# A change to a kernel

A Trainium2 kernel in raw Bass. Each change is traced through the code before it is run; then its result is given, and at the end why.

## The inputs

From the reference program:

~~~python
kernel_name = 'mk_macaron_d2_jaxref_r8_ab7d76'
~~~

The reference program's inputs, by name, type and shape:

~~~text
L0_attn_x: float32 [4, 1024, 256]
L0_attn_Wq: float32 [256, 256]
L0_attn_bq: float32 [256]
L0_attn_Wk: float32 [256, 256]
L0_attn_bk: float32 [256]
L0_attn_Wv: float32 [256, 256]
L0_attn_bv: float32 [256]
L0_attn_Wo: float32 [256, 256]
L0_attn_bo: float32 [256]
L0_ffn_w_router: float32 [256, 16]
L0_ffn_we1: float32 [16, 256, 128]
L0_ffn_we3: float32 [16, 256, 128]
L0_ffn_we2: float32 [16, 128, 256]
L0_ffn_ws1: float32 [256, 512]
L0_ffn_ws3: float32 [256, 512]
L0_ffn_ws2: float32 [512, 256]
L1_attn_Wq: float32 [256, 256]
L1_attn_Wk: float32 [256, 256]
L1_attn_Wv: float32 [256, 256]
L1_attn_Wp: float32 [256, 256]
L1_ffn_lut: float32 [16]
L1_ffn_gate_idx: int32 [688, 256]
L1_ffn_up_idx: int32 [688, 256]
L1_ffn_down_idx: int32 [256, 688]
~~~

## The kernel

This version passes the check below. Parts that the changes do not touch are left out, as marked.

~~~python
import concourse.bass as bass
from concourse import mybir
from contextlib import ExitStack
import itertools
ALU = mybir.AluOpType
ACT = mybir.ActivationFunctionType
AX = mybir.AxisListType
F32 = mybir.dt.float32
F32R = mybir.dt.float32r
BF16 = mybir.dt.bfloat16
I32 = mybir.dt.int32
P = 128
TOK = 4096
D = 256
KD = D // P
TILE = 512
SUB = TILE // P
TILES = TOK // TILE
E = 16
TOP_K = 4
# ... lines 21 to 41 left out
HEADS = 16
# ... lines 43 to 45 left out
QT = SEQ // P
VW = 32
BIG = -1e30
QUAD = P // VW
QUADS = HEADS // QUAD
SPLIT = 3
LOWEST = -3e38
# ... lines 53 to 58 stand in the diff
    for t in range(TILES):
        ahead = [("x", t + 1, 0), ("x", t + 1, 1)] if t + 1 < TILES else []
        behind = [("y", t - 1, 0), ("y", t - 1, 1)] if t > 0 else []
# ... lines 62 to 78 stand in the diff
                dve.wait_ge(add_step, (TOP_K - 1) * u + 2 * (k - 1) + s + 1)
            row = xs[:, s, :]
            last = dve.scalar_tensor_tensor(out=row, in0=y_sb[:, (u + s) % ring, k, :], scalar=cw_at[:, u + s, k:k + 1], in1=row,
                                            op0=ALU.mult, op1=ALU.add)
            last.then_inc(add_step if k < TOP_K - 1 else y_used, 1)
def project_phase(nc, name, before, x_in, w_qkv, b_qkv, q_dram, k_dram, v_sb, stack0, first_loaded, consts, combine=None, lookup=None):
    ident, eps, neg_half, identb = consts["ident"], consts["eps"], consts["neg_half"], consts["identb"]
    biased = b_qkv is not None
    RX = 3
# ... lines 88 to 90 left out
    with ExitStack() as ctx:
        def sb(n, shape, dt=F32):
            return ctx.enter_context(nc.sbuf_tensor(f"{name}_{n}", shape, dt))
        def ps(n, shape, dt=F32):
            return ctx.enter_context(nc.psum_tensor(f"{name}_{n}", shape, dt))
        used = PhaseSemaphores(nc)
        def sem(n):
            return used.new(f"{name}_{n}")
        w_raw = sb("w_raw", [P, 3, KD, D])
        w_hi = sb("w_hi", [P, 3, KD, D], F32R)
        w_lo = sb("w_lo", [P, 3, KD, D], F32R)
        x_sb = sb("x_sb", [P, RX, SUB, D])
        xn = sb("xn", [P, 2, SUB, D])
        stats = sb("stats", [P, SUB, 6])
        moments = sb("moments", [P, SUB, 2])
        minus = sb("minus", [P, SUB])
        var_eps = sb("var_eps", [P, SUB])
        rstd = sb("rstd", [P, 2, SUB])
# ... lines 109 to 135 left out
        xn_ready = sem("xn_ready")
# ... lines 137 to 144 left out
        qk_stored = [sem("qk_stored0"), sem("qk_stored1")]
# ... lines 146 to 152 stand in the diff
            add_step = sem("add_step")
            x_stored = [sem(f"x_stored{r}") for r in range(RX)]
            x_out_v = x_out.rearrange("(t s p) d -> t p s d", p=P, s=SUB)
        if lookup:
            lut, idx, w_dram = lookup
            LUT = lut.shape[0]
            INTER = idx[0].shape[1]
# ... lines 160 to 173 left out
            found = sb("found", [P, 2, TILE])
# ... lines 175 to 199 left out
        with nc.Block() as block:
            @block.sync
            def _(sp):
# ... lines 203 to 247 left out
                for t in range(TILES):
# ... lines 249 to 257 left out
                    for m in range(4):
                        dram = (q_dram, k_dram)[m // 2]
# ... lines 260 to 275 left out
            def _(pool):
                def rstd_of(n):
                    b = n % 2
                    pool.wait_ge(moments_done, n + 1)
                    if n >= 2:
                        pool.wait_ge(xn_ready, n - 1)
                    pool.tensor_tensor(var_eps[:, :], moments[:, :, 1], eps[:, :], ALU.add).then_inc(var_done, 1)
                    pool.wait_ge(var_done, n + 1)
                    pool.tensor_tensor(rstd[:, b, :], var_eps[:, :], neg_half[:, :], ALU.pow).then_inc(rstd_ready, 1)
                    pool.wait_ge(rstd_ready, n + 1)
# ... lines 286 to 302 stand in the diff
                pool.memset(pads[:, :, HD], 1.0).then_inc(ones_ready, 1)
                pool.wait_ge(ones_ready, 2)
            @block.tensor
            def _(pe):
                def chain(out, pairs):
                    for n, (a, b) in enumerate(pairs):
# ... lines 309 to 607 left out
    last = [0] * banks
    units, turns = [], []
    at = use = 0
# ... lines 611 to 617 left out
        at = (at + width) % banks
# ... lines 619 to 635 left out
    for at, ql, kl, count in STACK:
        to = slice(at * HD, (at + count) * HD)
        sp.dma_start(q_to[to, :, :], q_v[ql * HD:(ql + count) * HD, :]).then_inc(loaded, 16)
        sp.dma_start(k_to[to, :, :], k_v[kl * HD:(kl + count) * HD, :]).then_inc(loaded, 16)
def heads_phase(nc, name, before, q_dram, k_dram, v_sb, stack0, first_loaded, o_dram, inv_dram, x_in, x_out, w_o, b_o, consts):
    ident, identb = consts["ident"], consts["identb"]
    R = 3
# ... lines 643 to 645 left out
    S = len(STEPS)
# ... lines 647 to 652 left out
    UNIT_AT, TURN_AT = score_banks(NQ, SB)
# ... lines 654 to 656 left out
    RB, RX, RS = 2, 3, 4
# ... lines 658 to 671 left out
        def sb(n, shape, dt=F32):
            return ctx.enter_context(nc.sbuf_tensor(f"{name}_{n}", shape, dt))
# ... lines 674 to 676 left out
        def sem(n):
            return used.new(f"{name}_{n}")
# ... lines 679 to 688 left out
        w_hi = sb("w_hi", [P, KD, D], F32R)
        w_lo = sb("w_lo", [P, KD, D], F32R)
        b_row = sb("b_row", [P, D])
        x_sb = sb("x_sb", [P, RX, SUB, D])
# ... lines 693 to 1152 left out
def make_constants(nc, ctx):
    def sb(n, shape, dt=F32):
        return ctx.enter_context(nc.sbuf_tensor(n, shape, dt))
# ... lines 1156 to 1160 left out
    made = ctx.enter_context(nc.semaphore("made"))
    with nc.Block() as block:
        @block.gpsimd
        def _(pool):
# ... lines 1165 to 1169 left out
            for m in (ident, identb):
                pool.affine_select(out=m[:, :], in_=m[:, :], compare_op=ALU.not_equal, fill=1.0, base=0,
                                   pattern=[[-1, P]], channel_multiplier=1).then_inc(made, 1)
            pool.wait_ge(made, 2)
    return {"ident": ident, "identb": identb, "eps": eps, "neg_half": neg_half}
def route_phase(nc, name, before, x_in, x_mid, xs_dram, slot_dram, pad_dram, w_router, experts, shared, w_hi, w_lo, rows_at, cw_at, tiles, consts, soft):
    ident, eps, neg_half = consts["ident"], consts["eps"], consts["neg_half"]
    we1, we3, we2 = experts
    ws1, ws3, ws2 = shared
    NC = ws1.shape[1] // P
    HB = 2
    RX = 4
# ... lines 1182 to 1189 left out
    with ExitStack() as ctx:
        def sb(n, shape, dt=F32):
            return ctx.enter_context(nc.sbuf_tensor(f"{name}_{n}", shape, dt))
        def ps(n, shape, dt=F32):
            return ctx.enter_context(nc.psum_tensor(f"{name}_{n}", shape, dt))
        used = PhaseSemaphores(nc)
        def sem(n):
            return used.new(f"{name}_{n}")
        s_hi = sb("s_hi", [P, NC, 3 * D], F32R)
# ... lines 1199 to 1205 stand in the diff
        rstd = sb("rstd", [P, SUB])
# ... lines 1207 to 1215 left out
        logit = sb("logit", [P, SUB, E])
        shifted = sb("shifted", [P, SUB, E])
        row_max = sb("row_max", [P, SUB])
        top_in = sb("top_in", [P, SUB, E + TOP_K])
        top_out = sb("top_out", [P, SUB, E + TOP_K])
        top8 = sb("top8", [P, SUB, 8])
# ... lines 1222 to 1243 stand in the diff
        tiles_upto = w_raw[:, 1, 0:E * E].rearrange("p (e f) -> p e f", e=E)
# ... lines 1245 to 1247 left out
        slot_e = sb("slot_e", [P, 2])
        slot_from = sb("slot_from", [P, 2])
        slot_tile = sb("slot_tile", [P, 2])
        slot_row = sb("slot_row", [P, 2])
        slot_used = sb("slot_used", [P, 2])
        slot_off = sb("slot_off", [P, 2])
        slot_tab = sb("slot_tab", [P, 2, 2], I32)
        g_ps = ps("g_ps", [P, 2, TILE])
        u_ps = ps("u_ps", [P, 2, TILE])
# ... lines 1257 to 1269 left out
        consts_ready = sem("consts_ready")
# ... lines 1271 to 1275 left out
        xn_ready = sem("xn_ready")
# ... lines 1277 to 1283 left out
        chosen_ready = sem("chosen_ready")
# ... lines 1285 to 1290 stand in the diff
        slot_step = sem("slot_step")
# ... lines 1292 to 1294 left out
        slots_ready = sem("slots_ready")
# ... lines 1296 to 1307 left out
        STEPS_A, STEPS_B = 2, 5
# ... lines 1309 to 1322 left out
        with nc.Block() as block:
            @block.sync
            def _(sp):
# ... lines 1326 to 1337 left out
                def store_x(n):
                    sp.wait_ge(t_free, TURN["y", n, 1] + 1)
                    sp.dma_start(x_mid_v[n, :, :, :], x_sb[:, n % RX, :, :]).then_inc(x_stored[n % RX], 16)
                load_x(0)
                sp.dma_start(wr_raw[:, :, :], w_router.rearrange("(k p) e -> p k e", p=P)).then_inc(wr_loaded, 16)
                for c in range(NC):
                    load_w(c)
# ... lines 1345 to 1351 stand in the diff
                        load_w(c)
                    if t > 0:
# ... lines 1354 to 1357 left out
                sp.dma_start(pad_dram, pad_rows[0:1, :]).then_inc(pads_stored, 16)
                sp.wait_ge(pads_stored, 16)
                for e in range(0, E, PADS_READ):
                    if e == 2 * PADS_READ:
                        sp.wait_ge(slots_ready, 1)
                        for c in range(2):
                            some = min(P, SLOTS - c * P)
                            sp.dma_start(slot_dram[:, c * P:c * P + some].rearrange("k p -> p k"), slot_tab[0:some, :, c],
                                         allow_slow_non_contiguous=True).then_inc(slots_stored, 16)
                    _, first = nc.values_load_multi_w_load_instructions(
                        pad_dram[0:1, e:e + PADS_READ], engines=[mybir.EngineType.SP], min_val=0, max_val=SPARE - P,
                        skip_runtime_bounds_check_because="an expert has at most as many rows as there are tokens")
                    for row in first:
                        sp.dma_start(xs_dram[bass.ds(row, P), :], zeros[:, :]).then_inc(padded, 16)
                store_x(TILES - 1)
                sp.wait_ge(slots_stored, 32)
                sp.wait_ge(spare_zeroed, 16)
                for r in range(RX):
                    sp.wait_ge(x_stored[r], 16 * (TILES // RX))
                    sp.wait_ge(scattered[r], SCATTERED * (TILES // RX))
                sp.wait_ge(padded, 16 * E)
            @block.gpsimd
            def _(pool):
                def rstd_of(n):
                    pool.wait_ge(moments_done, n + 1)
                    pool.tensor_tensor(var_eps[:, :], moments[:, :, 1], eps[:, :], ALU.add).then_inc(var_done, 1)
                    pool.wait_ge(var_done, n + 1)
# ... lines 1385 to 1396 stand in the diff
                    last = pool.memset(region_top[:, e:e + 1], POS_TOP - e * REGION)
                last.then_inc(consts_ready, 1)
                for m in range(TOK // P):
                    last = pool.memset(cut_at[:, m:m + 1], float(m * P))
                last.then_inc(consts_ready, 1)
# ... lines 1402 to 1404 left out
                pool.affine_select(out=earlier[:, :], in_=earlier[:, :], compare_op=ALU.is_gt, fill=0.0, base=0,
                                   pattern=[[1, P]], channel_multiplier=-1).then_inc(consts_ready, 1)
                pool.affine_select(out=upto[:, :, :], in_=upto[:, :, :], compare_op=ALU.is_ge, fill=0.0, base=0,
                                   pattern=[[1, E], [-1, E]], channel_multiplier=0).then_inc(consts_ready, 1)
                pool.iota(slot_id[:, :], pattern=[[P, 2]], base=0, channel_multiplier=1,
                          allow_small_or_imprecise_dtypes=True).then_inc(consts_ready, 1)
                pool.iota(pad_base[:, :], pattern=[[REGION, E]], base=0, channel_multiplier=1,
                          allow_small_or_imprecise_dtypes=True).then_inc(consts_ready, 1)
# ... lines 1413 to 1419 left out
            def _(pe):
# ... lines 1421 to 1489 left out
                for t in range(TILES):
                    for c in range(NC):
                        g = t * NC + c
                        gate_up(g)
                        if g >= 2:
# ... lines 1495 to 1501 stand in the diff
                        if c >= 2 and t > 0:
# ... lines 1503 to 1558 left out
            def _(dve):
                def find_moments(n):
# ... lines 1561 to 1567 left out
                    for s in range(SUB):
                        last = dve.bn_aggr(moments[:, s, :], stats[:, s, :])
                    last.then_inc(moments_done, 1)
                def normalise(n):
                    dve.wait_ge(rstd_ready, n + 1)
# ... lines 1573 to 1579 stand in the diff
                    dve.wait_ge(xh_ready, KD * n + kd + 1)
                    dve.tensor_tensor(xT_lo[:, n % 2, kd, :], t_ps[:, :], xT_hi[:, n % 2, kd, :].bitcast(F32), ALU.subtract)\
                       .then_inc(t_free, 1)
                def shift(n):
                    step = (STEPS_A + STEPS_B) * n
# ... lines 1585 to 1592 left out
                def choose(n):
                    step = (STEPS_A + STEPS_B) * n + STEPS_A
# ... lines 1595 to 1608 left out
                    dve.tensor_scalar(chosen[:, b, :, :], top_out[:, :, 0:E], -1.5, None, ALU.is_lt).then_inc(route_step, 1)
                    dve.wait_ge(route_step, step + 5)
                    dve.tensor_tensor(cw_raw[:, :, :], top_in[:, :, 0:E], chosen[:, b, :, :], ALU.mult).then_inc(chosen_ready, 1)
                    dve.tensor_reduce(tile_sum[:, :], chosen[:, b, :, :].rearrange("p s e -> p e s"), AX.X, ALU.add)\
                       .then_inc(cw_ready, 1)
                    dve.wait_ge(chosen_ready, n + 1)
# ... lines 1615 to 1620 stand in the diff
                    dve.wait_ge(rank_full, n + 1)
                    dve.scalar_tensor_tensor(out=left[:, :, :], in0=r_ps[:, P:P + SUB * E].rearrange("p (s e) -> p s e", e=E),
                                             scalar=-1.0, in1=region_top[:, :].unsqueeze(1).to_broadcast([P, SUB, E]),
                                             op0=ALU.mult, op1=ALU.add).then_inc(rank_free, 1)
                    dve.wait_ge(rank_free, n + 1)
                    dve.tensor_tensor(place[:, :, :], left[:, :, :], chosen[:, b, :, :], ALU.mult).then_inc(slot_step, 1)
                    dve.wait_ge(cw_ready, 2 * n + 2)
                    dve.tensor_tensor(carry[:, 1 - b, :], carry[:, b, :], tile_sum[:, :], ALU.add).then_inc(slot_step, 1)
                    dve.wait_ge(slot_step, 5 * n + 1)
                    for s in range(SUB):
                        last = dve.max(place8[:, s, :], place[:, s, :])
                    last.then_inc(slot_step, 1)
                    dve.wait_ge(slot_step, 5 * n + 3)
                    dve.tensor_scalar(rows_at[:, rows, :], place8[:, :, 0:TOP_K], -1.0, POS_TOP, ALU.mult, ALU.add)\
                       .then_inc(rows_ready, 1)
                    dve.tensor_tensor(match[:, :, :, :], place[:, :, :].unsqueeze(2).to_broadcast([P, SUB, TOP_K, E]),
                                      place8[:, :, 0:TOP_K].unsqueeze(3).to_broadcast([P, SUB, TOP_K, E]), ALU.is_equal)\
                       .then_inc(slot_step, 1)
                    dve.wait_ge(slot_step, 5 * n + 4)
                    dve.tensor_tensor(match[:, :, :, :], match[:, :, :, :],
                                      cw[:, b, :, :].unsqueeze(2).to_broadcast([P, SUB, TOP_K, E]), ALU.mult).then_inc(slot_step, 1)
                    dve.wait_ge(slot_step, 5 * n + 5)
                    last = dve.tensor_reduce(cw_at[:, rows, :], match[:, :, :, :], AX.X, ALU.add)
# ... lines 1644 to 1650 left out
                def find_slots():
                    step = 5 * TILES
# ... lines 1653 to 1663 left out
                    dve.wait_ge(slot_step, step + 5)
                    dve.tensor_tensor(ended[:, :, :], slots_end[:, :].unsqueeze(1).to_broadcast(wide),
                                      slot_id[:, :].unsqueeze(2).to_broadcast(wide), ALU.is_le).then_inc(slot_step, 1)
                    dve.wait_ge(slot_step, step + 6)
                    dve.tensor_reduce(slot_e[:, :], ended[:, :, :], AX.X, ALU.add).then_inc(slot_step, 1)
                    dve.tensor_tensor(ended_at[:, :, :], ended[:, :, :], slots_end[:, :].unsqueeze(1).to_broadcast(wide),
                                      ALU.mult).then_inc(slot_step, 1)
                    dve.wait_ge(slot_step, step + 8)
                    dve.tensor_reduce(slot_from[:, :], ended_at[:, :, :], AX.X, ALU.max).then_inc(slot_step, 1)
                    dve.tensor_scalar(slot_used[:, :], slot_e[:, :], E - 0.5, None, ALU.is_lt).then_inc(slot_step, 1)
                    dve.tensor_scalar(slot_tab[:, 0, :], slot_e[:, :], float(E - 1), None, ALU.min).then_inc(slot_step, 1)
                    dve.wait_ge(slot_step, step + 9)
                    dve.tensor_tensor(slot_tile[:, :], slot_id[:, :], slot_from[:, :], ALU.subtract).then_inc(slot_step, 1)
                    dve.wait_ge(slot_step, step + 12)
                    dve.tensor_scalar(slot_off[:, :], slot_e[:, :], float(REGION), float(-SPARE), ALU.mult, ALU.add).then_inc(slot_step, 1)
                    dve.wait_ge(slot_step, step + 13)
                    dve.scalar_tensor_tensor(out=slot_row[:, :], in0=slot_tile[:, :], scalar=float(P), in1=slot_off[:, :],
                                             op0=ALU.mult, op1=ALU.add).then_inc(slot_step, 1)
                    dve.wait_ge(slot_step, step + 14)
                    dve.tensor_tensor(slot_from[:, :], slot_row[:, :], slot_used[:, :], ALU.mult).then_inc(slot_step, 1)
                    dve.wait_ge(slot_step, step + 15)
                    dve.tensor_scalar(slot_tab[:, 1, :], slot_from[:, :], float(SPARE), None, ALU.add).then_inc(slots_ready, 1)
                def product(g):
                    dve.wait_ge(gate_ready, g + 1)
                    dve.wait_ge(u_full, g + 1)
                    if g >= 2:
                        dve.wait_ge(h_ready, g - 1)
                    dve.scalar_tensor_tensor(out=hid[:, g % 2, :], in0=gate[:, g % 2, :], scalar=GAIN_SHARED, in1=u_ps[:, g % 2, :],
                                             op0=ALU.mult, op1=ALU.mult).then_inc(hid_ready, 1)
# ... lines 1693 to 1717 left out
                x_lo(0, 0)
# ... lines 1719 to 1728 stand in the diff
                for c in range(2, NC):
                    split_lo(c)
                for t in range(TILES):
                    for c in range(NC):
# ... lines 1733 to 1747 left out
                            add_y(t - 1, c - 2)
# ... lines 1749 to 1754 stand in the diff
                            split_lo(NC + 2 * t)
# ... lines 1756 to 1759 left out
                copy_y(TILES - 1)
# ... lines 1761 to 1773 stand in the diff
        def ps(n, shape, dt=F32):
            return ctx.enter_context(nc.psum_tensor(f"{name}_{n}", shape, dt))
# ... lines 1776 to 1782 stand in the diff
        hid = sb("hid", [P, RH, P])
# ... lines 1784 to 1793 stand in the diff
        y_ps = ps("y_ps", [P, 2, TILE])
        x_loaded = [sem(f"x_loaded{r}") for r in range(AHEAD)]
# ... lines 1796 to 1802 left out
        hh_ready = sem("hh_ready")
# ... lines 1804 to 1811 stand in the diff
            def _(sp):
                for s in range(SLOTS):
                    if s % BATCHED == 0:
                        _, rows = nc.values_load_multi_w_load_instructions(
                            slot_dram[1:2, s:s + BATCHED], engines=[SP_ENGINE], min_val=0, max_val=SPARE,
# ... lines 1817 to 1846 stand in the diff
            def _(pe):
                expert = {}
                def turn_x(s):
                    pe.wait_ge(x_loaded[s % AHEAD], 16 * (s // AHEAD + 1))
# ... lines 1851 to 1883 left out
                for i in range(SLOTS + 3):
                    if i % BATCHED == 0 and i < SLOTS:
                        _, found = nc.values_load_multi_w_load_instructions(
                            slot_dram[0:1, i:i + BATCHED], engines=[PE_ENGINE], min_val=0, max_val=E - 1,
                            skip_runtime_bounds_check_because=why)
# ... lines 1889 to 1899 left out
            def _(act):
# ... lines 1901 to 1910 left out
                def h_hi(s):
                    act.wait_ge(h_full, s + 1)
# ... lines 1913 to 1921 stand in the diff
                        h_hi(i - 2)
            @block.vector
            def _(dve):
# ... lines 1925 to 1942 left out
                for i in range(SLOTS + 3):
                    if i < SLOTS:
                        x_lo(i)
                    if 0 <= i - 1 < SLOTS:
                        product(i - 1)
                    if 0 <= i - 2 < SLOTS:
                        h_lo(i - 2)
# ... lines 1950 to 1962 stand in the diff
    FULL = NC - 1
    HALF = P // 2
    HB = 3
    RX = 4
# ... lines 1967 to 1971 left out
    with ExitStack() as ctx:
        def sb(n, shape, dt=F32):
            return ctx.enter_context(nc.sbuf_tensor(f"{name}_{n}", shape, dt))
        def ps(n, shape, dt=F32):
            return ctx.enter_context(nc.psum_tensor(f"{name}_{n}", shape, dt))
        used = PhaseSemaphores(nc)
        def sem(n):
            return used.new(f"{name}_{n}")
        w_hi = sb("w_hi", [P, NC, 3 * D], F32R)
        w_lo = sb("w_lo", [P, NC, 3 * D], F32R)
        w_raw = sb("w_raw", [P, NC, 3 * D])
        x_sb = sb("x_sb", [P, RX, SUB, D])
        xn = sb("xn", [P, 2, SUB, D])
        stats = sb("stats", [P, SUB, 6])
        moments = sb("moments", [P, SUB, 2])
        minus = sb("minus", [P, SUB])
        var_eps = sb("var_eps", [P, SUB])
        rstd = sb("rstd", [P, 2, SUB])
# ... lines 1990 to 2012 left out
        xn_ready = sem("xn_ready")
# ... lines 2014 to 2022 left out
        h_used = sem("h_used")
# ... lines 2024 to 2030 stand in the diff
            add_step = sem("add_step")
        x_in_v = x_in.rearrange("(t s p) d -> t p s d", p=P, s=SUB)
        x_out_v = x_out.rearrange("(t s p) d -> t p s d", p=P, s=SUB)
        def rows_of(c):
            return slice(0, P) if c < FULL else lower
        with nc.Block() as block:
# ... lines 2037 to 2058 left out
            def _(pool):
                def rstd_of(n):
                    b = n % 2
                    pool.wait_ge(moments_done, n + 1)
                    if n >= 2:
                        pool.wait_ge(xn_ready, n - 1)
                    pool.tensor_tensor(var_eps[:, :], moments[:, :, 1], eps[:, :], ALU.add).then_inc(var_done, 1)
                    pool.wait_ge(var_done, n + 1)
                    pool.tensor_tensor(rstd[:, b, :], var_eps[:, :], neg_half[:, :], ALU.pow).then_inc(rstd_ready, 1)
                    pool.wait_ge(rstd_ready, n + 1)
# ... lines 2069 to 2086 stand in the diff
                def chain(out, pairs, start, stop):
                    for n, (a, b) in enumerate(pairs):
# ... lines 2089 to 2291 left out
def attention_phase(nc, name, before, x_in, x_out, q_dram, k_dram, o_dram, inv_dram, w_qkv, b_qkv, w_o, b_o, consts, combine=None, lookup=None):
# ... lines 2293 to 2300 left out
def macaron(nc, t, out):
    def dram(name, shape, dt=F32):
        return nc.dram_tensor(name, shape, dt, kind="Internal").ap()
    INTER = t["L1_ffn_gate_idx"].shape[1]
    CHUNKS = -(-INTER // P)
    x1, x2, x4, x5 = (dram(f"x{n}", [TOK, D]) for n in (1, 2, 4, 5))
    x_mid = dram("x_mid", [TOK, D])
    q_dram = dram("q_dram", [BATCH, KD, SPLIT, P, SEQ], BF16)
    k_dram = dram("k_dram", [BATCH, KD, SPLIT, P, SEQ], BF16)
# ... lines 2310 to 2317 stand in the diff
    lookup = (t["L1_ffn_lut"], [t[f"L1_ffn_{w}_idx"] for w in ("gate", "up", "down")], w_dram)
    with ExitStack() as ctx:
        soft = [{n: [ctx.enter_context(nc.semaphore(f"moe{m}_{n}{r}")) for r in range(4)]
                 for n in ("scattered", "y_stored", "y_loaded")} for m in range(2)]
        rows_at = ctx.enter_context(nc.sbuf_tensor("rows_at", [P, TILES * SUB, TOP_K], I32))
# ... lines 2323 to 2334 stand in the diff
        with nc.Block() as block:
            @block.sync
            def _(sp):
                before.clear(sp)
        before.held.close()
_INS = ['L0_attn_x', 'L0_attn_Wq T', 'L0_attn_bq', 'L0_attn_Wk T', 'L0_attn_bk', 'L0_attn_Wv T', 'L0_attn_bv', 'L0_attn_Wo T',
# ... lines 2341 to 2352 left out
        name, _, turned = entry.partition(" ")
# ... lines 2354 to 2365 left out
~~~

## The check

Each version is built for the chip and then run in the instruction-level simulator with its race detector on. The run must end, and the outputs must be finite and agree with the reference within bounds. A version can fail by a data race, a semaphore race, a deadlock, NaN or inf, wrong values, a read of memory that it has not written, or a refusal by the build. The simulator fills memory that was never written with NaN and refuses most reads of bytes that still belong to an earlier tile.

## Change 1, to the kernel above

~~~diff
--- before.py
+++ after.py
@@ -53,6 +53,8 @@
 REGION = TOK + P
 SLOTS = TOK * TOP_K // P + E
 SPARE = E * REGION
+DX = D + E
+ROWS_Y = TOK * TOP_K
 POS_TOP = float(1 << 17)
 def turns_of_tiles(inputs_first):
     order = [("x", 0, 0), ("x", 0, 1)]
@@ -62,17 +64,16 @@
         order += ahead + behind if inputs_first else behind + ahead
     order += [("y", TILES - 1, 0), ("y", TILES - 1, 1)]
     return {key: n for n, key in enumerate(order)}
-def gather_rows(pool, u, y_sb, y_used, y_loaded, ys_dram, rows_at):
+def load_rows_y(pool, u, y_sb, y_used, y_loaded, y_dram):
     r = u % y_sb.shape[1]
     if u >= y_sb.shape[1]:
         pool.wait_ge(y_used, u - y_sb.shape[1] + 1)
-    for k in range(TOP_K):
-        pool.indirect_dma_start(y_sb[:, r, k, :], None, ys_dram, bass.IndirectOffsetOnAxis(rows_at[:, u, k:k + 1], 0))\
-            .then_inc(y_loaded[r], 16)
+    rows = y_dram[u * P * TOP_K:(u + 1) * P * TOP_K, :].rearrange("(p k) d -> p k d", k=TOP_K)
+    pool.dma_start(y_sb[:, r, :, :], rows).then_inc(y_loaded[r], 16)
 def add_pair(dve, u, xs, y_sb, y_loaded, cw_at, add_step, y_used):
     ring = y_sb.shape[1]
     for s in range(2):
-        dve.wait_ge(y_loaded[(u + s) % ring], 64 * ((u + s) // ring + 1))
+        dve.wait_ge(y_loaded[(u + s) % ring], 16 * ((u + s) // ring + 1))
     for k in range(TOP_K):
         for s in range(2):
             if k:
@@ -146,7 +147,7 @@
         v_full = sem("v_full")
         v_ready = sem("v_ready")
         if combine:
-            x_out, ys_dram, rows_at, cw_at, y_loaded = combine
+            x_out, y_dram, cw_at, y_loaded = combine
             RY = len(y_loaded)
             y_sb = stack0[:, :, :, :].rearrange("p a h t -> p (a h t)").bitcast(F32).rearrange("p (r k d) -> p r k d", r=RY, k=TOP_K)
             y_used = sem("y_used")
@@ -286,17 +287,15 @@
                     pool.wait_ge(minus_ready, n + 1)
                     pool.tensor_tensor(shift[:, b, :], minus[:, :], rstd[:, b, :], ALU.mult).then_inc(shift_ready, 1)
                 def gather(u):
-                    gather_rows(pool, u, y_sb, y_used, y_loaded, ys_dram, rows_at)
+                    load_rows_y(pool, u, y_sb, y_used, y_loaded, y_dram)
                 pads = v_sb[:, :].rearrange("p (n w) -> p n w", w=VW)
                 if combine:
                     for u in range(SUB):
                         gather(u)
                 for t in range(TILES):
-                    if combine and t + 1 < TILES:
-                        gather((t + 1) * SUB)
                     rstd_of(t)
                     if combine and t + 1 < TILES:
-                        for s in range(1, SUB):
+                        for s in range(SUB):
                             gather((t + 1) * SUB + s)
                 pool.memset(pads[:, :, HD:VW], 0.0).then_inc(ones_ready, 1)
                 pool.wait_ge(ones_ready, 1)
@@ -1199,7 +1198,7 @@
         s_lo = sb("s_lo", [P, NC, 3 * D], F32R)
         w_raw = sb("w_raw", [P, RAW, 3 * D])
         x_sb = sb("x_sb", [P, RX, SUB, D])
-        xn = sb("xn", [P, RX, SUB, D])
+        xn = sb("xn", [P, RX, SUB, DX])
         stats = sb("stats", [P, SUB, 6])
         moments = sb("moments", [P, SUB, 2])
         var_eps = sb("var_eps", [P, SUB])
@@ -1222,22 +1221,24 @@
         top_sum = sb("top_sum", [P, SUB])
         inv_sum = sb("inv_sum", [P, SUB])
         chosen = sb("chosen", [P, 2, SUB, E], BF16)
-        cw_raw = sb("cw_raw", [P, SUB, E])
+        cw_raw = logit
         cw = sb("cw", [P, 2, SUB, E])
         carry = sb("carry", [P, 2, E], BF16)
         tile_sum = sb("tile_sum", [P, E])
-        left = sb("left", [P, SUB, E])
+        left = shifted
         place = sb("place", [P, SUB, E])
         place8 = sb("place8", [P, SUB, 8])
         match = sb("match", [P, SUB, TOP_K, E])
         earlier = sb("earlier", [P, P], BF16)
         ones = sb("ones", [P, P], BF16)
         region_top = sb("region_top", [P, E])
-        zeros = sb("zeros", [P, D])
+        zeros = sb("zeros", [P, DX])
+        before_e = sb("before_e", [P, 2, SUB, E + E // 2], BF16)
+        first_y = sb("first_y", [P, SUB])
         pad_base = sb("pad_base", [P, E])
         pad_rows = sb("pad_rows", [P, E], I32)
         cut_at = sb("cut_at", [P, TOK // P])
-        upto = sb("upto", [P, E, E])
+        upto = sb("upto", [P, E, E], BF16)
         slot_id = sb("slot_id", [P, 2])
         count = sb("count", [P, E])
         over = w_raw[:, 0, 0:E * TOK // P].rearrange("p (e m) -> p e m", e=E)
@@ -1285,6 +1286,8 @@
         rank_full = sem("rank_full")
         rank_free = sem("rank_free")
         rows_ready = sem("rows_ready")
+        ahead_step = sem("ahead_step")
+        cum_ready = sem("cum_ready")
         cw_ready = sem("cw_ready")
         spare_zeroed = sem("spare_zeroed")
         count_full = sem("count_full")
@@ -1345,7 +1348,7 @@
                 for n in range(1, RX):
                     load_x(n)
                 before.clear(sp)
-                sp.wait_ge(consts_ready, 1)
+                sp.wait_ge(consts_ready, 2)
                 sp.dma_start(xs_dram[SPARE:SPARE + P, :], zeros[:, :]).then_inc(spare_zeroed, 16)
                 for t in range(TILES):
                     for c in (NC + 2 * t, NC + 2 * t + 1):
@@ -1385,12 +1388,18 @@
                     pool.tensor_tensor(rstd[:, :], var_eps[:, :], neg_half[:, :], ALU.pow).then_inc(rstd_ready, 1)
                 def scatter(n, subs):
                     pool.wait_ge(rows_ready, n + 1)
+                    pool.wait_ge(ahead_step, 5 * (n + 1))
                     for s in subs:
                         for k in range(TOP_K):
                             pool.indirect_dma_start(xs_dram, bass.IndirectOffsetOnAxis(rows_at[:, n * SUB + s, k:k + 1], 0),
                                                     xn[:, n % RX, s, :], None).then_inc(scattered[n % RX], 16)
                 rstd_of(0)
-                pool.memset(zeros[:, :], 0.0).then_inc(consts_ready, 1)
+                pool.memset(zeros[:, 0:D], 0.0).then_inc(consts_ready, 1)
+                pool.iota(zeros[:, D:DX], pattern=[[P, E]], base=ROWS_Y, channel_multiplier=1,
+                          allow_small_or_imprecise_dtypes=True).then_inc(consts_ready, 1)
+                pool.memset(before_e[:, :, :, 0:E // 2], 0.0).then_inc(consts_ready, 1)
+                pool.iota(first_y[:, :], pattern=[[P * TOP_K, SUB]], base=-1, channel_multiplier=TOP_K,
+                          allow_small_or_imprecise_dtypes=True).then_inc(consts_ready, 1)
                 pool.memset(ones[:, :], 1.0).then_inc(consts_ready, 1)
                 pool.memset(carry[:, 0, :], 0.0).then_inc(consts_ready, 1)
                 for e in range(E):
@@ -1495,7 +1504,7 @@
                             down(g - 2)
                         if c == 0:
                             if t == 0:
-                                pe.wait_ge(consts_ready, 9)
+                                pe.wait_ge(consts_ready, 12)
                             ranks(t)
                         if c < 2 and t + 1 < TILES:
                             x_turn(t + 1, c)
@@ -1573,7 +1582,7 @@
                     if n >= RX:
                         dve.wait_ge(scattered[n % RX], SCATTERED * (n // RX))
                     for s in range(SUB):
-                        last = dve.tensor_scalar(xn[:, n % RX, s, :], x_sb[:, n % RX, s, :], moments[:, s, 0:1], rstd[:, s:s + 1],
+                        last = dve.tensor_scalar(xn[:, n % RX, s, 0:D], x_sb[:, n % RX, s, :], moments[:, s, 0:1], rstd[:, s:s + 1],
                                                  ALU.subtract, ALU.mult)
                     last.then_inc(xn_ready, 1)
                 def x_lo(n, kd):
@@ -1615,6 +1624,22 @@
                     dve.scalar_tensor_tensor(out=cw[:, b, :, :], in0=cw_raw[:, :, :], scalar=GAIN_ROUTED,
                                              in1=inv_sum[:, :].unsqueeze(2).to_broadcast([P, SUB, E]),
                                              op0=ALU.mult, op1=ALU.mult).then_inc(cw_ready, 1)
+                def find_rows_y(n):
+                    pad = E // 2
+                    counted = chosen[:, n % 2, :, :]
+                    b = before_e[:, :, :, :]
+                    dve.wait_ge(xn_ready, n + 1)
+                    dve.tensor_copy(b[:, 0, :, pad:], counted).then_inc(ahead_step, 1)
+                    for step, back in enumerate((1, 2, 4)):
+                        dve.wait_ge(ahead_step, 5 * n + step + 1)
+                        dve.tensor_tensor(b[:, (step + 1) % 2, :, pad:], b[:, step % 2, :, pad:], b[:, step % 2, :, pad - back:pad - back + E],
+                                          ALU.add).then_inc(ahead_step, 1)
+                    dve.wait_ge(ahead_step, 5 * n + 4)
+                    dve.tensor_tensor(b[:, 0, :, pad:], b[:, 1, :, pad:], b[:, 1, :, 0:E], ALU.add).then_inc(cum_ready, 1)
+                    dve.wait_ge(cum_ready, n + 1)
+                    dve.scalar_tensor_tensor(out=xn[:, n % RX, :, D:DX], in0=b[:, 0, :, pad:], scalar=float(n * TILE * TOP_K),
+                                             in1=first_y[:, :].unsqueeze(2).to_broadcast([P, SUB, E]), op0=ALU.add, op1=ALU.add)\
+                       .then_inc(ahead_step, 1)
                 def locate(n):
                     b = n % 2
                     rows = slice(n * SUB, (n + 1) * SUB)
@@ -1719,10 +1744,11 @@
                 x_lo(0, 1)
                 split_lo(0)
                 dve.wait_ge(pads_ready, 1)
-                dve.wait_ge(consts_ready, 9)
+                dve.wait_ge(consts_ready, 12)
                 shift(0)
                 find_moments(1)
                 choose(0)
+                find_rows_y(0)
                 split_lo(1)
                 locate(0)
                 normalise(1)
@@ -1749,6 +1775,7 @@
                         if c == 2 and t + 1 < TILES:
                             shift(t + 1)
                             choose(t + 1)
+                            find_rows_y(t + 1)
                         if c == 3 and t + 2 < TILES:
                             normalise(t + 2)
                         if c == 3:
@@ -1761,13 +1788,14 @@
                 for half in range(2):
                     add_y(TILES - 1, half)
         before.give_way(used)
-def expert_phase(nc, name, before, xs_dram, ys_dram, slot_dram, w_hi, w_lo, rows_at, tiles, consts, soft):
+def expert_phase(nc, name, before, xs_dram, y_dram, slot_dram, w_hi, w_lo, consts, soft):
     ident = consts["ident"]
     AHEAD = 4
     y_stored = soft["y_stored"]
     BATCHED = 4
     RH = 3
-    PE_ENGINE, SP_ENGINE = mybir.EngineType.PE, mybir.EngineType.SP
+    RI = 2 * AHEAD
+    PE_ENGINE, SP_ENGINE, ACT_ENGINE = mybir.EngineType.PE, mybir.EngineType.SP, mybir.EngineType.Activation
     with ExitStack() as ctx:
         def sb(n, shape, dt=F32):
             return ctx.enter_context(nc.sbuf_tensor(f"{name}_{n}", shape, dt))
@@ -1776,7 +1804,7 @@
         used = PhaseSemaphores(nc)
         def sem(n):
             return used.new(f"{name}_{n}")
-        x_sb = sb("x_sb", [P, AHEAD, D])
+        x_sb = sb("x_sb", [P, AHEAD, DX])
         xT_hi = sb("xT_hi", [P, RH, KD, P], F32R)
         xT_lo = sb("xT_lo", [P, RH, KD, P], F32R)
         gate = sb("gate", [P, 2, P])
@@ -1784,10 +1812,7 @@
         hT_hi = sb("hT_hi", [P, RH, P], F32R)
         hT_lo = sb("hT_lo", [P, RH, P], F32R)
         y_sb = sb("y_sb", [P, AHEAD, D])
-        rows_x = sb("rows_x", [P, TILES * SUB * TOP_K])
-        rows_y = sb("rows_y", [P, TILES * SUB * TOP_K])
-        moved = sb("moved", [P, TILES * SUB * TOP_K])
-        gap = sb("gap", [P, E])
+        rows_y = sb("rows_y", [P, RI], I32)
         xT_ps = ps("xT_ps", [P, 2, TILE])
         gu_ps = ps("gu_ps", [P, 2, TILE])
         hT_ps = ps("hT_ps", [P, 2, TILE])
@@ -1804,8 +1829,7 @@
         hl_ready = sem("hl_ready")
         y_full = sem("y_full")
         y_ready = sem("y_ready")
-        rows_step = sem("rows_step")
-        moved_step = sem("moved_step")
+        rows_ready = sem("rows_ready")
         why = "the routing bounds it: experts are at most 15, rows lie in the sorted arrays"
         with nc.Block() as block:
             @block.sync
@@ -1817,30 +1841,16 @@
                             skip_runtime_bounds_check_because=why)
                     if s >= AHEAD:
                         sp.wait_ge(x_full, s - AHEAD + 1)
+                        sp.wait_ge(rows_ready, s - AHEAD + 1)
                     sp.dma_start(x_sb[:, s % AHEAD, :], xs_dram[bass.ds(rows[s % BATCHED], P), :]).then_inc(x_loaded[s % AHEAD], 16)
                 before.clear(sp)
             @block.gpsimd
             def _(pool):
-                def move_rows(e):
-                    pool.wait_ge(rows_step, 2 * e)
-                    pool.tensor_scalar(moved[:, :], rows_x[:, :], float(e * REGION), gap[:, e - 1:e], ALU.is_ge, ALU.mult)\
-                        .then_inc(moved_step, 1)
-                    pool.wait_ge(moved_step, e + 1)
-                    pool.tensor_tensor(rows_y[:, :], rows_y[:, :], moved[:, :], ALU.add).then_inc(rows_step, 2)
-                at = rows_at[:, :, :].rearrange("p u k -> p (u k)")
-                pool.tensor_copy(rows_x[:, :], at).then_inc(rows_step, 1)
-                pool.tensor_scalar(gap[:, :], tiles[:, :], float(P), float(-REGION), ALU.mult, ALU.add).then_inc(rows_step, 1)
-                pool.wait_ge(rows_step, 2)
-                pool.tensor_copy(rows_y[:, :], rows_x[:, :]).then_inc(moved_step, 1)
-                pool.wait_ge(moved_step, 1)
                 for s in range(SLOTS):
                     pool.wait_ge(y_ready, s + 1)
-                    pool.dma_start(ys_dram[s * P:(s + 1) * P, :], y_sb[:, s % AHEAD, :]).then_inc(y_stored[s % AHEAD], 16)
-                    if s % 8 == 0 and 1 <= s // 8 < E:
-                        move_rows(s // 8)
-                pool.wait_ge(rows_step, 2 * E)
-                pool.tensor_copy(at, rows_y[:, :]).then_inc(rows_step, 1)
-                pool.wait_ge(rows_step, 2 * E + 1)
+                    pool.wait_ge(rows_ready, s + 1)
+                    pool.indirect_dma_start(y_dram, bass.IndirectOffsetOnAxis(rows_y[:, s % RI:s % RI + 1], 0), y_sb[:, s % AHEAD, :], None)\
+                        .then_inc(y_stored[s % AHEAD], 16)
                 for r in range(AHEAD):
                     pool.wait_ge(y_stored[r], 16 * (SLOTS // AHEAD))
             @block.tensor
@@ -1913,9 +1923,22 @@
                     if s >= RH:
                         act.wait_ge(y_full, s - RH + 1)
                     act.activation(hT_hi[:, s % RH, :], hT_ps[:, s % 2, 0:P], ACT.Copy).then_inc(hh_ready, 1)
+                def take_rows(s):
+                    if s >= RI:
+                        act.wait_ge(y_stored[s % AHEAD], 16 * ((s - RI) // AHEAD + 1))
+                    act.activation(rows_y[:, s % RI:s % RI + 1], x_sb[:, s % AHEAD, D:DX][:, bass.ds(expert[s], 1)], ACT.Copy)\
+                        .then_inc(rows_ready, 1)
+                expert = {}
                 for i in range(SLOTS + 2):
+                    if i % BATCHED == 0 and i < SLOTS:
+                        _, found = nc.values_load_multi_w_load_instructions(
+                            slot_dram[0:1, i:i + BATCHED], engines=[ACT_ENGINE], min_val=0, max_val=E - 1,
+                            skip_runtime_bounds_check_because=why)
+                        for k in range(BATCHED):
+                            expert[i + k] = found[k]
                     if i < SLOTS:
                         x_hi(i)
+                        take_rows(i)
                     if 0 <= i - 1 < SLOTS:
                         silu(i - 1)
                     if 0 <= i - 2 < SLOTS:
@@ -1950,13 +1973,13 @@
                     if 0 <= i - 3 < SLOTS:
                         copy_y(i - 3)
         before.give_way(used)
-def moe_phase(nc, name, before, x_in, x_mid, xs_dram, ys_dram, slot_dram, pad_dram, rows_at, cw_at, w_router, we1, we3, we2, ws1, ws3, ws2, consts, soft):
+def moe_phase(nc, name, before, x_in, x_mid, xs_dram, y_dram, slot_dram, pad_dram, rows_at, cw_at, w_router, we1, we3, we2, ws1, ws3, ws2, consts, soft):
     with nc.sbuf_tensor(f"{name}_tiles", [P, E], F32) as tiles:
         with nc.sbuf_tensor(f"{name}_w_hi", [P, E, 3 * D], F32R) as w_hi:
             with nc.sbuf_tensor(f"{name}_w_lo", [P, E, 3 * D], F32R) as w_lo:
                 route_phase(nc, f"{name}_route", before, x_in, x_mid, xs_dram, slot_dram, pad_dram, w_router, (we1, we3, we2), (ws1, ws3, ws2),
                             w_hi, w_lo, rows_at, cw_at, tiles, consts, soft)
-                expert_phase(nc, f"{name}_expert", before, xs_dram, ys_dram, slot_dram, w_hi, w_lo, rows_at, tiles, consts, soft)
+                expert_phase(nc, f"{name}_expert", before, xs_dram, y_dram, slot_dram, w_hi, w_lo, consts, soft)
 def lut_phase(nc, name, before, x_in, x_out, w_dram, inter, consts, combine=None):
     ident, eps, neg_half = consts["ident"], consts["eps"], consts["neg_half"]
     NC = -(-inter // P)
@@ -2024,7 +2047,7 @@
         y0_free = sem("y0_free")
         y1_free = sem("y1_free")
         if combine:
-            ys_dram, rows_at, cw_at, y_loaded = combine
+            y_dram, cw_at, y_loaded = combine
             RY = len(y_loaded)
             y_sb = sb("y_sb", [P, RY, TOP_K, D])
             y_used = sem("y_used")
@@ -2069,18 +2092,14 @@
                     pool.wait_ge(minus_ready, n + 1)
                     pool.tensor_tensor(shift[:, b, :], minus[:, :], rstd[:, b, :], ALU.mult).then_inc(shift_ready, 1)
                 def gather(u):
-                    gather_rows(pool, u, y_sb, y_used, y_loaded, ys_dram, rows_at)
+                    load_rows_y(pool, u, y_sb, y_used, y_loaded, y_dram)
                 if combine:
                     for u in range(SUB):
                         gather(u)
                 for t in range(TILES):
-                    ahead = 2 if t else 1
-                    if combine and t + 1 < TILES:
-                        for s in range(ahead):
-                            gather((t + 1) * SUB + s)
                     rstd_of(t)
                     if combine and t + 1 < TILES:
-                        for s in range(ahead, SUB):
+                        for s in range(SUB):
                             gather((t + 1) * SUB + s)
             @block.tensor
             def _(pe):
@@ -2310,8 +2329,8 @@
     o_dram = dram("o_dram", [BATCH, QUADS, P, SEQ])
     inv_dram = dram("inv_dram", [TILES, HEADS, TILE])
     w_dram = dram("w_dram", [P, CHUNKS * 3 * D])
-    xs_dram = dram("xs_dram", [SPARE + P, D])
-    ys_dram = dram("ys_dram", [SLOTS * P, D])
+    xs_dram = dram("xs_dram", [SPARE + P, DX])
+    y_dram = dram("y_dram", [ROWS_Y + E * P, D])
     slot_dram = dram("slot_dram", [2, 256], I32)
     pad_dram = dram("pad_dram", [1, E], I32)
     moe = [t[f"L0_ffn_{w}"] for w in ("w_router", "we1", "we3", "we2", "ws1", "ws3", "ws2")]
@@ -2323,12 +2342,12 @@
         cw_at = ctx.enter_context(nc.sbuf_tensor("cw_at", [P, TILES * SUB, TOP_K], F32))
         consts = make_constants(nc, ctx)
         before = PhaseSemaphores(nc)
-        moe_phase(nc, "moe0", before, t["L0_attn_x"], x_mid, xs_dram, ys_dram, slot_dram, pad_dram, rows_at, cw_at, *moe, consts, soft[0])
+        moe_phase(nc, "moe0", before, t["L0_attn_x"], x_mid, xs_dram, y_dram, slot_dram, pad_dram, rows_at, cw_at, *moe, consts, soft[0])
         attention_phase(nc, "attn0", before, x_mid, x2, q_dram, k_dram, o_dram, inv_dram, [t[f"L0_attn_W{w}"] for w in "qkv"],
                         [t[f"L0_attn_b{w}"] for w in "qkv"], t["L0_attn_Wo"], t["L0_attn_bo"], consts,
-                        (x1, ys_dram, rows_at, cw_at, soft[0]["y_loaded"]), lookup)
-        moe_phase(nc, "moe1", before, x2, x_mid, xs_dram, ys_dram, slot_dram, pad_dram, rows_at, cw_at, *moe, consts, soft[1])
-        lut_phase(nc, "lut0", before, x_mid, x4, w_dram, INTER, consts, (ys_dram, rows_at, cw_at, soft[1]["y_loaded"]))
+                        (x1, y_dram, cw_at, soft[0]["y_loaded"]), lookup)
+        moe_phase(nc, "moe1", before, x2, x_mid, xs_dram, y_dram, slot_dram, pad_dram, rows_at, cw_at, *moe, consts, soft[1])
+        lut_phase(nc, "lut0", before, x_mid, x4, w_dram, INTER, consts, (y_dram, cw_at, soft[1]["y_loaded"]))
         attention_phase(nc, "attn1", before, x4, x5, q_dram, k_dram, o_dram, inv_dram, [t[f"L1_attn_W{w}"] for w in "qkv"], None,
                         t["L1_attn_Wp"], None, consts)
         lut_phase(nc, "lut1", before, x5, out, w_dram, INTER, consts)
~~~

### Trace

1. The diff, in order.
- Constants: `DX` = 272, `ROWS_Y` = 16384.
- `gather_rows` becomes `load_rows_y`: one direct DMA per unit. The `add_pair` wait falls from 64 to 16 per turn.
- Attention `combine` tuple and the pool gather order.
- Route: `xn` and `zeros` widen to 272. `cw_raw` aliases `logit`, and `left` aliases `shifted`. `before_e` and `first_y` are new, `upto` becomes BF16, and `ahead_step` and `cum_ready` are new. `consts_ready` waits go 1→2 and 9→12, and `find_rows_y` is added.
- Expert: `x_sb` widens. `rows_y` becomes an I32 ring of 8, `move_rows` is removed, ACT gains `take_rows`, and pool scatters into `y_dram`.
- Lut gather order, DRAM shapes and call arguments.

2. `consts_ready`. Three increments are added: the `zeros` iota, the `before_e` memset and the `first_y` iota. 9 + 3 = 12 matches the DVE and PE waits. SP waits for 2, and the first two increments are the memset of `zeros[:, 0:D]` and the iota of `zeros[:, D:DX]`, both on pool. A count of 2 therefore covers both halves before the `SPARE` rows are stored. The hidden lines 1402-1404 lie before the affine selects and are unchanged.

3. `find_rows_y` counts, n=0. The copy brings `ahead_step` to 1. Trips wait 1, 2, 3 and leave 2, 3, 4. The last add waits 4 and sets `cum_ready` 1; the final operation sets 5. For n=3 the waits are 16, 17, 18, 19 and the end is 20; for n=7 the end is 40. Pool waits `5 * (n + 1)`: 5, 20, 40. Each read after write on Vector has a wait, which the Trainium skill's Vector page requires.

4. Halves of `before_e`. The trips go 0→1 (back 1), 1→0 (back 2), 0→1 (back 4), then 1→0 with `0:E` (back 8). Is the pad read unwritten? Columns 0:8 of both halves are memset before count 12, and columns 8:24 are written by each preceding step. The result is the inclusive count over 16 experts, at most 4 and exact in bf16. Every overwrite of a half follows a wait on its reader. Across tiles, the next copy comes after `choose(n+1)`, whose waits and Vector instructions stand between.

5. The row formula: `first_y[p,s]` = 512s + 4p - 1, plus 2048n, plus the count. For n=0, s=0, p=0 the rows are 0 to 3; for n=7, s=3, p=127 they are 14336+1536+508+0..3, ending at 16383. `load_rows_y` reads `u*512 + 4p + k`, with u = 4n+s, so shapes are [128,4,256] on both sides. Does k mean the same in `cw_at`? `place` is `POS_TOP - e*REGION - rank`, and REGION 4224 exceeds any rank, so `dve.max` orders by rising e. The count also rises with e, so k=0 is the lowest chosen expert in both.

6. `xn` reuse. `normalise(n)` waits `scattered` before overwriting, and `find_rows_y(n)` waits `xn_ready, n + 1`, so columns 256:272 are written after the older scatter ended. `normalise(t+1)` is issued a tile before `find_rows_y(t+1)`; `find_rows_y(0)` follows the setup normalisation. Pool waits both `rows_ready` and `ahead_step`, so the wider row is whole when scattered. Row lengths of `xn` and `xs_dram` are both 272.

7. Aliases. `left` is written in `locate(n)` after `choose(n)` has consumed top values derived from `shifted`. `shift(n+1)` follows `locate(n)` in Vector order, and `place` was waited by `slot_step, 5 * n + 1`. `cw_raw` is written at the end of `choose`, after the shift consumed `logit`. The hidden readers of `logit` and `shifted` cannot be seen. `upto` holds 0 and 1, exact in bf16. Space in route: 1024+64+384+16 added, 256+256+512 removed, net 464 bytes per partition. The total cannot be formed.

8. Expert loads. `take_rows(s)` follows `x_hi(s)` on ACT, which takes PE's transposed tile; `turn_x` waited `x_loaded`. SP reloads the place only after `rows_ready, s - AHEAD + 1`: s=4 waits 1, s=143 waits 140. The column `bass.ds(expert[s], 1)` is 0 to 15 within 16. ACT reads fp32 SBUF and writes I32 SBUF; values up to 18431 convert exactly.

9. `rows_y` ring. s=8 waits `y_stored[0]` ≥ 16, the store of slot 0. s=75 waits `y_stored[3]` ≥ 16*17, the store of 67, entry 16 of its ring. s=143 waits 16*34, the store of 135. A cycle? The store of s-8 needs `h_hi(s-8)`, issued at ACT trip s-6, and Vector's `copy_y(s-8)` at trip s-5, whose product needs silu(s-6) at ACT trip s-5. All precede ACT trip s, so there is none. Pool waits `rows_ready, s + 1` and `y_ready` before using the index and data. Removed `move_rows` took `rows_step` and `moved_step` with it, and no printed wait on either remains.

10. Padding destinations. `zeros` column e on partition p is 16384+128e+p. A partial tile of expert e contains at most 127 pads at successive p, so one DMA names unique rows. Different experts use different rows. `y_dram` has 18432 rows, and 18431 is the highest index.

11. Unused slots. `slot_tab[:,0]` is clipped to 15 and the row is `SPARE`, so every unused slot targets rows 18304 to 18431. There are 144 slots and roughly 136 used. Are two such scatters ordered? Slot s is ordered only after the slots up to s-4, through the `y_sb` ring; s and s-1 are not ordered. The Trainium skill's DMA page says one queue gives no completion order. This is a real write-after-write overlap. Its bytes are zeros in each case (zero x gives zero y), and no combine load reads past row 16383. Values cannot suffer. Whether the detector resolves data-dependent scatter rows, and then counts two writes on one pool queue as unordered, is not shown. The passing kernel's unordered scatters into `xs_dram` rule out a detector that counts the whole destination.

12. Combine. `y_loaded[r]` gets 16 per load; u=0 waits 16, u=4 waits 32, u=31 waits 128 for a ring of 4. Ring reuse waits `y_used`. Moving gathers behind `rstd_of(t)`: u=4 needs unit 0 used, and `rstd_of(0)` needs tile 0's moments, so the printed lines show no cycle. In attention one early gather could never satisfy a pair, so nothing depended on it. In lut two were early from t=1 on, and the Vector order there is left out. Each direct load reads rows stored before pool's closing `y_stored` waits.

13. Weighing. Counts, indices, rings and bounds close. The riskiest access is the repeated scatter of unused slots to the expert-15 dump rows. No line orders neighbouring ones, but they write equal, unread bytes, and detection through runtime indices is doubtful. The useful rows are closed by `pool.wait_ge(rows_ready, s + 1)` and the final `y_stored` waits. The forecast is a pass, with a data race as the chief alternative.

Verdict before the run: it passes the check (chance of passing: 64 in 100).

### Result

The version failed with a data race.

~~~text
RaceCondition: Single-core race (core 0)
WRITE(y_dram) without proper synchronization with prior op WRITE(y_dram) that updates moe0_y_stored2 to 544, but this WRITE only waited on moe0_y_stored2 >= 528. Both are SDMA packets (numbered per (queue, engine) ring, over the whole run, in the order their producers registered them): prior is packet #262 on SWDGE queue 0 (qPoolDynamic) engine 8; current is packet #263 on SWDGE queue 0 (qPoolDynamic) engine 0: different SDMA engines of one queue, and nothing but a waited semaphore orders packets across engines. Remedy: wait the earlier DMA's semaphore before issuing the later one, or keep eve [cut]
Prior Instruction I-5245 :  PL DMACopy out=[dt.float32@y_dram_set:[[256, 18432], [1, 256]]] in=[dt.float32@moe0_expert_y_sb_set+512:[[1024, 128], [1, 256]], dt.int32@moe0_expert_rows_y_set+6:[[8, 128], [1, 1]], R[Pool_last_index_5243]] queue=qPoolDynamic mode=Copy oob_is_err=True cce_op=AluOpType.bypass single_packet=False ant_dge_precooked=False  update:S[moe0_y_stored2]+=16
Current Instruction I-5250 :  PL DMACopy out=[dt.float32@y_dram_set:[[256, 18432], [1, 256]]] in=[dt.float32@moe0_expert_y_sb_set+768:[[1024, 128], [1, 256]], dt.int32@moe0_expert_rows_y_set+7:[[8, 128], [1, 1]], R[Pool_last_index_5248]] queue=qPoolDynamic mode=Copy oob_is_err=True cce_op=AluOpType.bypass single_packet=False ant_dge_precooked=False  update:S[moe0_y_stored3]+=16
~~~

## Trying a fix

Step 11 found this. Counts 544 and 528 of `moe0_y_stored2` are slots 134 and 130, and current I-5250 is slot 135. Pool must wait for the previous scatter once s exceeds 128: 16384 rows fill 128 slots, so expert 15's pads or unused slots start there.

~~~diff
--- before.py
+++ after.py
@@ -1850,4 +1850,6 @@
                     pool.wait_ge(y_ready, s + 1)
                     pool.wait_ge(rows_ready, s + 1)
+                    if s > ROWS_Y // P:
+                        pool.wait_ge(y_stored[(s - 1) % AHEAD], 16 * ((s - 1) // AHEAD + 1))
                     pool.indirect_dma_start(y_dram, bass.IndirectOffsetOnAxis(rows_y[:, s % RI:s % RI + 1], 0), y_sb[:, s % AHEAD, :], None)\
                         .then_inc(y_stored[s % AHEAD], 16)
~~~

Slot 135 now waits for `y_stored[2]` at 544, and the chain from slot 129 to 143 orders every writer of expert 15's dump rows, partial tile included. Each awaited store is already issued, and the next increment of its semaphore follows the wait, so neither a deadlock nor a semaphore race appears. The main risk is a later fault that the first race hid, such as the moved loads in the lut phase, whose Vector order is left out. Chance of passing: 82 in 100.

The patched version passed the check.

The run confirms that the added wait removes the reported race and that no other fault showed; the patched version was not run on a chip. The patch cures the fault by ordering each scatter from slot 129 on after the one before. That is more order than needed: used slots past 128 that write none of expert 15's dump rows also wait, and their overlap with the previous scatter is given up. The change otherwise stays whole.

## Why change 1 failed

A waited completion semaphore orders writes across SDMA engines, and sharing one queue does not, as the message and the Trainium skill's DMA page say. Before the change, `ys_dram[s * P:(s + 1) * P, :]` gave every slot its own block, so no such wait was needed.

Only the checker objects: zero inputs give zeros on both sides, and `load_rows_y` stops at row 16383.

The trace in hindsight. Step 11 found the unordered overlap and set it aside with "Values cannot suffer"; step 13 let it go with "detection through runtime indices is doubtful". The check fails a data race whatever the bytes. The step's own remark, that passing scatters into `xs_dram` exclude a whole-tensor detector, already suggested that real rows are compared, since those rows are distinct.

Step 10 said "Different experts use different rows" and stopped. It did not set expert 15's padding, from 16384 + 128·15 = 18304, beside the same rows of the unused slots, so step 11 named only pairs of unused slots. The engines in the message, 8 and 0, make the reported pair likely that padding, on high partitions, against the first unused slot. The patched version orders both kinds of pair: expert 15 has padding only if more than 128 slots are used, so its last tile is at slot 128 or later, and so is every unused slot.

The recounted waits, the ring of 8 and the net 464 bytes stand.

To carry over. When per-slot stores become scatters through an index table, list the rows that padding and unused slots write as well. Two DMAs in flight that write the same dump row need an order between them (here a waited semaphore) or separate rows under this check, even if the bytes are equal and never read.
